# A change to a kernel

A Trainium2 kernel in raw Bass. Each change is traced through the code before it is run; then its result is given, and at the end why.

## The inputs

From the reference program:

~~~python
kernel_name = 'mk_adaln_ffn_d4_seqx_r8_6ba9fa'
~~~

The reference program's inputs, by name, type and shape:

~~~text
x: float32 [64, 32, 128]
cond_8: float32 [64, 8]
L0_cond_weight: float32 [8, 128, 128]
L0_cond_mask: float32 [128, 128]
L0_cond_bias: float32 [128]
L0_ffn_Wg: float32 [8, 128]
L0_ffn_ln_scale: float32 [8, 128]
L0_ffn_ln_bias: float32 [8, 128]
L0_ffn_W1: float32 [8, 128, 32]
L0_ffn_b1: float32 [8, 32]
L0_ffn_W2: float32 [8, 32, 128]
L0_ffn_b2: float32 [8, 128]
L1_cond_skill_gate: float32 [8, 128, 512]
L1_cond_skill_up: float32 [8, 128, 512]
L1_cond_skill_down: float32 [8, 512, 128]
L1_cond_shared_gate: float32 [128, 512]
L1_cond_shared_up: float32 [128, 512]
L1_cond_shared_down: float32 [512, 128]
L1_ffn_gate_w: float32 [128, 32]
L1_ffn_shared_gate_w: float32 [128, 256]
L1_ffn_shared_up_w: float32 [128, 256]
L1_ffn_shared_down_w: float32 [256, 128]
L1_ffn_routed_gate_w: float32 [32, 128, 256]
L1_ffn_routed_up_w: float32 [32, 128, 256]
L1_ffn_routed_down_w: float32 [32, 256, 128]
L2_cond_W_base: float32 [128, 128]
L2_cond_b_base: float32 [128]
L2_cond_As: float32 [8, 16, 128]
L2_cond_Bs: float32 [8, 128, 16]
L2_ffn_weight: float32 [128, 128]
L2_ffn_ln_gamma: float32 [128]
L2_ffn_ln_beta: float32 [128]
L3_cond_W_up: float32 [8, 256, 128]
L3_cond_b_up: float32 [8, 256]
L3_cond_W_gate: float32 [8, 256, 128]
L3_cond_b_gate: float32 [8, 256]
L3_cond_W_down: float32 [8, 128, 256]
L3_cond_b_down: float32 [8, 128]
L3_ffn_k0: bool [256, 512]
L3_ffn_k1: bool [512, 512]
L3_ffn_k2: bool [512, 128]
L3_ffn_s0: float32 []
L3_ffn_s1: float32 []
L3_ffn_s2: float32 []
~~~

## The kernel

This version passes the check below. Parts that the changes do not touch are left out, as marked.

~~~python
from contextlib import ExitStack
import numpy as np
import concourse.bass as bass
from concourse import mybir
F32 = mybir.dt.float32
F32R = mybir.dt.float32r
BF16 = mybir.dt.bfloat16
I32 = mybir.dt.int32
U8 = mybir.dt.uint8
ALU = mybir.AluOpType
ACT = mybir.ActivationFunctionType
AX_X = mybir.AxisListType.X
P = 128
NSEQ, SEQ = 64, 32
NTOK = NSEQ * SEQ
NT = NTOK // P
SPT = P // SEQ
CH = 512
NC = NTOK // CH
TPC = CH // P
E = 8
H0 = 32
I1 = 512
EF, IF = 32, 256
# ... lines 25 to 27 left out
def worst_groups(rows, experts, size):
    return (rows + experts * (size - 1)) // size
G1 = worst_groups(2 * NSEQ, E, SPT)
GF = worst_groups(NTOK, EF, P)
# ... lines 32 to 38 left out
def f32_constants():
    p = np.arange(P)[:, None]
    q = np.arange(P)[None, :]
    return {
# ... lines 43 to 47 left out
        "place": np.tile(np.arange(SPT * G1)[None, :], (P, 1)),
        "group": np.tile(np.arange(max(G1, GF, G3))[None, :], (P, 1)),
        "steps_seq": np.tile(SPT * np.arange(NSEQ // SPT)[None, :], (P, 1)),
        "steps_tile": np.tile(P * np.arange(NT)[None, :], (P, 1)),
        "rev": np.tile(EF - np.arange(EF)[None, :], (P, 1)),
# ... lines 53 to 57 left out
        "inner": np.tile((np.arange(EF * NT)[None, :] % NT != 0), (P, 1)),
    }
def bf16_constants():
    p = np.arange(P)[:, None]
    q = np.arange(P)[None, :]
    return {
        "ident": (p == q),
        "before": (p < q),
        "ones": np.ones((P, P)),
        "quad": np.concatenate([(q // SEQ == r) & (p >= 0) for r in range(SPT)], 1),
        "pair": np.concatenate([p * (q // SEQ == r) for r in range(SPT)], 1),
        "spread": np.repeat(np.arange(E)[None, :] == p, H0, 1),
    }
def packed(parts, dtype):
    at, where = 0, {}
    for name, a in parts.items():
        where[name] = (at, a.shape[1])
        at += a.shape[1]
    return np.ascontiguousarray(np.concatenate([np.asarray(a, np.float32) for a in parts.values()], 1)).astype(dtype), where
def constants():
    return packed(f32_constants(), np.float32), packed(bf16_constants(), mybir.dt.np(BF16))
class Lane:
    def __init__(self, sem):
        self.sem, self.count, self.todo, self.passed = sem, 0, [], {}
    def do(self, make, *waits):
        self.wait(*waits)
        self.count += 1
        self.todo.append(lambda e: make(e).then_inc(self.sem, 1))
        return (self.sem, self.count)
    def go(self, make, *waits):
        self.wait(*waits)
        self.todo.append(make)
    def wait(self, *waits):
        for w in waits:
            if w is None:
                continue
            if isinstance(w, list):
                self.wait(*w)
                continue
            sem, value = w
            if self.passed.get(id(sem), 0) < value:
                self.passed[id(sem)] = value
                self.todo.append(lambda e, sem=sem, value=value: e.wait_ge(sem, value))
    def last(self):
        return (self.sem, self.count) if self.count else None
    def play(self, e):
        for make in self.todo:
            make(e)
class Arrivals:
    def __init__(self, sem):
        self.sem, self.count = sem, 0
    def dma(self, lane, make, *waits):
        lane.wait(*waits)
        self.count += 16
        lane.todo.append(lambda e: make(e).then_inc(self.sem, 16))
        return (self.sem, self.count)
def bc(ap, n):
    return ap.unsqueeze(2).broadcast_to([ap.shape[0], ap.shape[1], n])
def bm(ap, m):
    return ap.unsqueeze(1).broadcast_to([ap.shape[0], m, ap.shape[1]])
def split(ap, m):
    return ap.rearrange("p (m n) -> p m n", m=m)
def tiles_of(ap):
    return ap.rearrange("(t p) d -> p t d", p=P)
def run(steps):
    last = None
    for last in steps:
        pass
    return last
def last_of(steps):
    last = None
    for last in steps:
        yield
    return last
def interleave(chains, first):
    chains, now = list(zip(chains, first)), 0
    while chains:
        chains = [(c, at) for c, at in chains if now < at or next(c, run) is not run]
        now += 1
class Core:
    pass
def start(nc, ctx, A, out, where32, where16):
    core = Core()
    core.nc, core.ctx, core.A, core.out = nc, ctx, A, out
    core.where32, core.where16 = where32, where16
    core.pe, core.act, core.dve, core.pool, core.sp = (
        Lane(semaphore(core, "done_" + n)) for n in ("pe", "act", "dve", "pool", "sp"))
    core.arrivals = {}
    memory(core)
    return core
def semaphore(core, name):
    return core.ctx.enter_context(core.nc.semaphore(name))
def arrival(core, name):
    if name not in core.arrivals:
        core.arrivals[name] = Arrivals(semaphore(core, "moved_" + name))
    return core.arrivals[name]
def move(core, lane, name, to, of, *waits):
    return arrival(core, name).dma(lane, lambda e: e.dma_start(to, of), *waits)
def gather(core, name, to, of, index, *waits):
    at = bass.IndirectOffsetOnAxis(index, 0)
    return arrival(core, name).dma(core.pool, lambda e: e.indirect_dma_start(to, None, of, at), *waits)
def scatter(core, name, to, index, of, *waits):
    at = bass.IndirectOffsetOnAxis(index, 0)
    return arrival(core, name).dma(core.pool, lambda e: e.indirect_dma_start(to, at, of, None), *waits)
def memory(core):
# ... lines 163 to 165 left out
    core.ctx.enter_context(nc.sbuf_tensor("arena", [P, (nc.sbuf_bytes_remaining - 128) // 4], F32))
    size_of = {F32: 4, F32R: 4, BF16: 2, I32: 4, U8: 1}
    top = [base]
    def put(name, shape, dt=F32, at=top):
        tensor = nc.alloc_sbuf_tensor_at(name, shape, dt, offset=at[0])
        at[0] += -(-int(np.prod(shape[1:])) * size_of[dt] // 32) * 32
        return tensor
    core.cst = put("cst", [P, sum(n for _, n in core.where32.values())])
    core.csb = put("csb", [P, sum(n for _, n in core.where16.values())], BF16)
    core.x_tok = put("x_tok", [P, NT, P])
    core.mix = put("mix", [P, NT, P])
    core.xT = put("xT", [P, NTOK])
    core.small = put("small", [P, 1700])
    core.ints = put("ints", [P, 4 * G1 + 4 * NT + GF + 2 * G3 + 16], I32)
    core.hotb1 = put("hotb1", [P, E], BF16)
    core.hotb3 = put("hotb3", [P, E], BF16)
    core.at1 = put("at1", [P, SPT * G1], BF16)
    core.at3 = put("at3", [P, SPT * G3], BF16)
    core.rows = put("rows", [P, 4, P])
    core.rowsT = put("rowsT", [P, 2, P])
    core.gated = put("gated", [P, 2, I1])
    core.hid = put("hid", [P, 2, I1])
    core.hidT = put("hidT", [P, 2, I1])
    core.chosen = put("chosen", [P, 2, 2, CH])
    core.result = put("result", [P, 3, P])
    feed = top[0]
    core.w1f = put("w1f", [P, (EF + 1) * W1F])
    core.late = -(-(top[0] + (E + 1) * W1C * 4 - end) // (W1F * 4))
    mixture = top[0] - core.late * W1F * 4
    top = [mixture]
    core.w1c = put("w1c", [P, (E + 1) * W1C], at=top)
    assert top[0] <= end and core.late > 0
    at = [feed]
    core.l0w = put("l0w", [P, (E + 1) * P], at=at)
    core.maskT = core.l0w[:, E * P:]
    core.cond_all = put("cond_all", [P, E * NSEQ], at=at)
    core.scaled = put("scaled", [P, 2, E, CH], at=at)
    core.l0p = put("l0p", [P, L0P], at=at)
    core.w10, core.w20 = core.l0p[:, 0:E * H0], split(core.l0p[:, E * H0:E * H0 + 2 * P], 2)
    core.lnsT, core.wg0, core.b10, core.l0b = (core.l0p[:, L0P - b:L0P - a] for a, b in (
        (E + 3, 3 * E + 3), (3, E + 3), (1, 3), (0, 1)))
    core.b10s = put("b10s", [P, 2], at=at)
    core.w10s = put("w10s", [P, E * H0], at=at)
    core.w10b = put("w10b", [P, E * H0], at=at)
    core.b20 = put("b20", [E, 3 * P], at=at)
    core.b20p = put("b20p", [E, 3 * P], BF16, at=at)
    core.oh0 = put("oh0", [P, NT * E], BF16, at=at)
    core.ohT = put("ohT", [E, NTOK], BF16, at=at)
    core.h0 = put("h0", [P, 2, NTOK], at=at)
    core.yT = put("yT", [P, NTOK], at=at)
    core.xhat = put("xhat", [P, NT, P], at=at)
    assert at[0] <= mixture, (at[0], mixture)
    core.bhi = put("bhi", [P, 2, 4 * CH], F32R, at=[mixture])
    core.blo = put("blo", [P, 2, 4 * CH], F32R, at=[mixture + 8 * CH * 4])
    at = [mixture + core.late * W1F * 4]
    core.w3c = put("w3c", [P, E * W3C], at=at)
    tokens = [at[0]]
    core.counts, core.running, core.compared = (
        put(name, [P, NT * EF], at=tokens) for name in ("counts", "running", "compared"))
    core.hotF = put("hotF", [P, NT * EF], BF16, at=tokens)
    core.bias3 = put("bias3", [3, E * W3C], BF16, at=at)
    assert tokens[0] <= at[0]
    core.adaT = put("adaT", [P, P], at=at)
    core.wbT = put("wbT", [P, P], at=at)
    core.adbT = put("adbT", [P, P], at=at)
    core.bb2 = put("bb2", [P, P], at=at)
    core.lng2 = put("lng2", [P, 2], at=at)
    core.wraw = put("wraw", [P, P], at=at)
    core.wq = put("wq", [P, P], at=at)
    core.s3 = put("s3", [P, 3], at=at)
    assert at[0] <= end, (at[0], end)
    at = [feed]
    core.b3 = put("b3", [E, B3C], at=at)
    core.b3rest = put("b3rest", [E, 2 * B3C], at=at)
    core.b3p = put("b3p", [E, 3 * B3C], BF16, at=at)
    core.hsT = put("hsT", [P, 2, CH], at=at)
    core.z2 = put("z2", [P, 2, CH], at=at)
    core.kraw = put("kraw", [P, 2 * F3 + 4 * F3 + 4 * P], U8, at=at)
    core.kf = put("kf", [P, 2 * F3], at=at)
    core.w3a = put("w3a", [P, F3], F32R, at=at)
    core.w3b = put("w3b", [P, 4 * F3], F32R, at=at)
    core.w3d = put("w3d", [P, 4 * P], F32R, at=at)
    core.uhi = put("uhi", [P, 2, CH], F32R, at=at)
    core.ulo = put("ulo", [P, 2, CH], F32R, at=at)
    core.hf = put("hf", [P, 2, CH], at=at)
    core.ahi = put("ahi", [P, 2, 4 * CH], F32R, at=at)
    core.alo = put("alo", [P, 2, 4 * CH], F32R, at=at)
    assert at[0] <= mixture, (at[0], mixture)
    core.bank = [core.ctx.enter_context(nc.psum_tensor(f"bank{i}", [P, CH], F32)) for i in range(8)]
    core.freed = [None] * 8
    core.small_at = core.ints_at = 0
    core.rows_free, core.rowsT_free, core.result_sent = [None] * 4, [None] * 2, [None] * 3
    core.gated_free, core.hid_free, core.hidT_free = [None] * 2, [None] * 2, [None] * 2
    def dram(name, n):
        return nc.dram_tensor(name, [n, P], F32).ap()
    core.x1_rows = dram("x1_rows", NTOK)
    core.mix1_rows = dram("mix1_rows", SPILL1 + P * G1)
    core.sorted_rows = dram("sorted_rows", P * GF)
    core.ffn1_rows = dram("ffn1_rows", P * GF)
    core.x3_rows = dram("x3_rows", NTOK)
    core.mix3_rows = dram("mix3_rows", P * G3)
def c32(core, name, rows=P):
    at, n = core.where32[name]
    return core.cst[0:rows, at:at + n]
def c16(core, name, rows=P):
    at, n = core.where16[name]
    return core.csb[0:rows, at:at + n]
def some(core, n):
    core.small_at += n
    assert core.small_at <= core.small.shape[1], core.small_at
    return core.small[:, core.small_at - n:core.small_at]
def some_ints(core, n):
    core.ints_at += n
    assert core.ints_at <= core.ints.shape[1], core.ints_at
    return core.ints[:, core.ints_at - n:core.ints_at]
def first_loads(core):
    A, sp, act = core.A, core.sp, core.act
    core.got_maps = move(core, act, "l0w", core.l0w[:, :], A["l0w"])
    core.got_xT = [move(core, sp if c % 2 == 0 else act, f"xT_{c}", core.xT[:, c * CH:(c + 1) * CH], A["xT"][:, c * CH:(c + 1) * CH])
                   for c in range(1)]
    core.got_cond_all = move(core, sp, "cond_all", core.cond_all[:, :], A["cond_all"].partition_broadcast(P))
    core.cond2 = some(core, E)
    core.got_cond = [move(core, sp, "cond_a", core.cond2[0:NSEQ, :], A["cond"]),
                     move(core, sp, "cond_b", core.cond2[NSEQ:P, :], A["cond"])]
    core.got0 = move(core, act, "l0p", core.l0p[:, :], A["l0p"])
    core.got_xT += [move(core, sp if c % 2 == 0 else act, f"xT_{c}", core.xT[:, c * CH:(c + 1) * CH], A["xT"][:, c * CH:(c + 1) * CH])
                    for c in range(1, NC)]
    core.got_b20 = move(core, act, "b20", core.b20[:, 0:P], A["b20"])
    core.got_csb = move(core, act, "csb", core.csb[:, :], A["csb"])
    core.got_cst = move(core, sp, "cst", core.cst[:, :], A["cst"])
    core.condT, core.gate_w = some(core, NSEQ), some(core, EF)
# ... lines 297 to 306 left out
    core.rows_free[0] = core.zeroed
def first_max(core, logits, m, n, best, tmp, hot, *waits):
    dve, top = core.dve, some(core, m)
    s = dve.do(lambda e: e.tensor_reduce(best, logits, AX_X, ALU.max), *waits)
    yield
    s = dve.do(lambda e: e.tensor_tensor(tmp, logits, bc(best, n), ALU.is_ge), s)
    yield
    s = dve.do(lambda e: e.tensor_tensor(tmp, tmp, bm(c32(core, "rev")[:, 0:n], m), ALU.mult), s)
    yield
    s = dve.do(lambda e: e.tensor_reduce(top, tmp, AX_X, ALU.max), s)
    yield
    yield dve.do(lambda e: e.tensor_tensor(hot, tmp, bc(top, n), ALU.is_equal), s)
def mean_rstd(core, stats, n, eps, *waits):
    dve = core.dve
# ... lines 321 to 331 left out
def bf16_parts(core, x, parts, rest, *waits):
    dve, n = core.dve, x.shape[-1]
    s = dve.do(lambda e: e.tensor_copy(parts[:, 0:n], x), *waits)
    s = dve.do(lambda e: e.tensor_tensor(rest[:, 0:n], x, parts[:, 0:n], ALU.subtract), s)
    s = dve.do(lambda e: e.tensor_copy(parts[:, n:2 * n], rest[:, 0:n]), s)
    s = dve.do(lambda e: e.tensor_tensor(rest[:, n:2 * n], rest[:, 0:n], parts[:, n:2 * n], ALU.subtract), s)
    return dve.do(lambda e: e.tensor_copy(parts[:, 2 * n:3 * n], rest[:, n:2 * n]), s)
def products(core, make, n, *waits):
    core.pe.wait(*waits)
    for i in range(n - 1):
        core.pe.go(lambda e, i=i: make(e, i))
    return core.pe.do(lambda e: make(e, n - 1))
def transposes(core, k, of, *waits):
    return products(core, lambda e, t: e.transpose(core.bank[k][:, t * P:(t + 1) * P], of(t), c32(core, "ident")),
                    TPC, *waits)
def choose(core):
# ... lines 348 to 380 left out
    core.have_pairs = dve.do(lambda e: e.tensor_scalar(core.hfirst, hot1, first, None, ALU.mult))
def route(core, hot, hotb, at, groups, columns, weights, absent):
    dve = core.dve
    b, k = core.bank[7], 7
    s = dve.do(lambda e: e.tensor_copy(hotb[:, :], hot), core.have_pairs)
    yield
    m = products(core, lambda e, i: e.matmul(b[:, i * E:(i + 1) * E], c16(core, ("before", "ones")[i]), hotb[:, :],
# ... lines 388 to 397 left out
    yield
    s = dve.do(lambda e: e.tensor_tensor(pos, pos, hot, ALU.mult), s)
    s = dve.do(lambda e: e.tensor_reduce(place, pos, AX_X, ALU.add), s)
    if absent:
# ... lines 402 to 445 left out
def route_mixtures(core):
# ... lines 447 to 458 left out
    core.have_back3 = core.freed[7] = core.dve.do(lambda e: e.tensor_scalar(
        core.back3, core.bank[7][:, 0:NT], float(SEQ), c32(core, "within"), ALU.mult, ALU.add), m)
def layer0(core, routing, following):
    pe, act, dve, pool = core.pe, core.act, core.dve, core.pool
    yT, bank, freed = core.yT, core.bank, core.freed
# ... lines 464 to 469 left out
    def first_matrices():
        have_w10s = pool.do(lambda e: e.tensor_tensor(split(core.w10s[:, :], E), split(core.w10, E), bc(core.lnsT[:, 0:E], H0), ALU.mult), core.got0)
        s = pool.do(lambda e: e.tensor_tensor(split(core.w10b[:, :], E), split(core.w10, E), bc(core.lnsT[:, E:2 * E], H0), ALU.mult))
        m = products(core, lambda e, h: e.matmul(bank[6][:, h:h + 1], core.w10b[:, h * P:(h + 1) * P], c32(core, "ones")[:, 0:1],
                                                 start=True, stop=True), 2, s, core.got_cst, freed[6])
        freed[6] = dve.do(lambda e: e.tensor_tensor(core.b10s[:, :], core.b10, bank[6][:, 0:2], ALU.add), m, core.got0)
        ready["first"] = [have_w10s, freed[6]]
        ready["b20"] = bf16_parts(core, core.b20[:, 0:P], core.b20p, core.b20[:, P:3 * P], core.got_b20)
    have_yT = []
    have_scaled = {}
    def scalings():
        for c in range(NC):
            for g in range(E):
                if c == 0:
                    w = core.l0w[:, g * P:(g + 1) * P]
                    dve.do(lambda e, w=w: e.tensor_tensor(w, w, core.maskT, ALU.mult), core.got_maps)
                have_scaled[c, g] = dve.do(lambda e, g=g, c=c: e.tensor_tensor(
                    split(core.scaled[:, c % 2, g, :], nseq), split(core.xT[:, c * CH:(c + 1) * CH], nseq),
                    bc(core.cond_all[:, g * NSEQ + c * nseq:g * NSEQ + (c + 1) * nseq], SEQ), ALU.mult),
                    core.got_xT[c], core.got_cond_all, scaled_free[c % 2])
                if g % 2:
                    yield
# ... lines 492 to 504 left out
    def chunk(c):
# ... lines 506 to 518 left out
        tmp = some(core, TPC * E)
        hot = run(first_max(core, split(bank[b2][:, 0:TPC * E], TPC), TPC, E, best[:, c * TPC:(c + 1) * TPC], split(tmp, TPC), split(oh0, TPC), have_lg))
        freed[b2] = hot
        for t in range(TPC):
            s = dve.do(lambda e, t=t: e.tensor_scalar(
                core.xhat[:, tiles[t], :], bank[b1][:, t * P:(t + 1) * P], minus[:, t:t + 1], rstd[:, t:t + 1], ALU.add, ALU.mult), ok)
        freed[b1] = s
        yield
        half = bank[b2][0:E, 0:CH // 2].bitcast(BF16)
        m = products(core, lambda e, t: e.transpose(half[:, t * P:(t + 1) * P], oh0[:, t * E:(t + 1) * E], c16(core, "ident")),
                     TPC, hot, core.got_csb, freed[b2])
        have_ohT = freed[b2] = act.do(lambda e: e.activation(core.ohT[:, cols], half, ACT.Copy), m)
        m = transposes(core, b3, lambda t: core.xhat[:, tiles[t], :], s, freed[b3])
        have_xhT = freed[b3] = act.do(lambda e: e.activation(core.xT[:, cols], bank[b3][:, :], ACT.Copy), m)
        yield
        for h, k, k2 in ((0, b0, b2), (1, b3, b1)):
            m = products(core, lambda e, _, h=h, k=k: e.matmul(bank[k][:, :], core.w10s[:, h * P:(h + 1) * P], core.xT[:, cols],
                                                               start=True, stop=True), 1, have_xhT, ready["first"], freed[k])
            m2 = products(core, lambda e, _, h=h, k2=k2: e.matmul(
                bank[k2][:, :], core.csb[0:E, spread + h * P:spread + (h + 1) * P], core.ohT[:, cols],
                start=True, stop=True), 1, have_ohT, freed[k2])
            freed[k] = act.do(lambda e, h=h, k=k: e.activation(
                core.gated[:, h, :], bank[k][:, :], ACT.Gelu, bias=core.b10s[:, h:h + 1], scale=1.0), m, ready["first"], gated_free[h])
            have_h = freed[k2] = gated_free[h] = dve.do(lambda e, h=h, k2=k2: e.tensor_tensor(
                core.h0[:, h, cols], core.gated[:, h, :], bank[k2][:, :], ALU.mult), freed[k], m2)
        yield
        def product(e, n):
            t, n = divmod(n, 5)
            j = tiles[t]
            to = bank[b1][:, t * P:(t + 1) * P]
            if n < 2:
                return e.matmul(to, core.h0[:, n, j * P:(j + 1) * P], core.w20[:, n, :], start=n == 0, stop=False)
            return e.matmul(to, core.ohT[:, j * P:(j + 1) * P], core.b20p[:, (n - 2) * P:(n - 1) * P], start=False, stop=n == 4)
        m = products(core, product, 5 * TPC, have_h, ready["b20"], freed[b1])
        rows = core.x_tok[:, c * TPC:(c + 1) * TPC, :]
        s = core.have_x1[c] = freed[b1] = dve.do(lambda e: e.tensor_tensor(rows, rows, split(bank[b1][:, :], TPC), ALU.add), m, core.got_x)
        core.kept_x1 = move(core, core.sp, "x1_rows", tiles_of(core.x1_rows)[:, c * TPC:(c + 1) * TPC, :], rows, s)
    per = E // 2
    last = 2 + per * NC
    interleave([scalings(), maps(), routing, *(chunk(c) for c in range(NC)), routing, following],
               first=[0, 2, 1, *(2 + per * (c + 1) for c in range(NC)), 1, last])
def experts(core, n, item):
    pe, act, dve, bank, freed = core.pe, core.act, core.dve, core.bank, core.freed
    items, state = [], [dict() for _ in range(n)]
    rowsT_free, gated_free, hid_free, hidT_free = core.rowsT_free, core.gated_free, core.hid_free, core.hidT_free
    def turn(i):
        items.append(item(i))
        it, s = items[i], state[i]
        if "turned" in it:
            s["xT"], s["have_xT"] = it["turned"]
            return
        rows, have = it["rows"]
        m = products(core, lambda e, _: e.transpose(bank[6][:, 0:P], rows, c32(core, "ident")), 1, have, core.freed[6])
        if "slot" in it:
            core.rows_free[it["slot"]] = m
        s["xT"] = core.rowsT[:, i % 2, :]
        s["have_xT"] = freed[6] = dve.do(lambda e: e.tensor_copy(s["xT"], bank[6][:, 0:P]), m, rowsT_free[i % 2])
    def first_products(i):
        it, s = items[i], state[i]
        width, bias = it["width"], it.get("bias")
        g = i % 2
        u, up_at = (g + 2, 0) if width == I1 else (g, width)
        reg = s["first"] = {}
        if not isinstance(it["first"], int):
            column, have = it["first"]
            pe.wait(have)
            pe.go(lambda e: reg.setdefault("v", e.value_load(column, min_val=0, max_val=it["most"])))
        else:
            reg["v"] = it["first"]
        pe.wait(it.get("have_w"), s["have_xT"], freed[g], freed[u])
        if width == I1:
            pe.go(lambda e: e.matmul(bank[g][:, :], s["xT"], it["w"][:, bass.ds(reg["v"], CH)], start=True, stop=True))
            s["gu"] = pe.do(lambda e: e.matmul(bank[u][:, :], s["xT"], it["w"][:, bass.ds(reg["v"] + CH, CH)], start=True, stop=True))
        else:
            if bias is not None:
                pe.go(lambda e: e.matmul(bank[g][:, :], c16(core, "ones")[0:3, :], bias[:, bass.ds(reg["v"], CH)], start=True, stop=False))
            s["gu"] = pe.do(lambda e: e.matmul(bank[g][:, :], s["xT"], it["w"][:, bass.ds(reg["v"], CH)], start=bias is None, stop=True))
        rowsT_free[i % 2] = s["gu"]
        a = act.do(lambda e: e.activation(core.gated[:, i % 2, 0:width], bank[g][:, 0:width], it["func"]), s["gu"], gated_free[i % 2])
        d = dve.do(lambda e: e.tensor_tensor(core.hid[:, i % 2, 0:width], core.gated[:, i % 2, 0:width],
                                             bank[u][:, up_at:up_at + width], ALU.mult), a, hid_free[i % 2])
        gated_free[i % 2] = freed[u] = s["have_hid"] = d
        if g != u:
            freed[g] = a
    def turn_hidden(i):
        s, k, width = state[i], 4 + i % 2, items[i]["width"]
        m = products(core, lambda e, b: e.transpose(bank[k][:, b * P:(b + 1) * P], core.hid[:, i % 2, b * P:(b + 1) * P], c32(core, "ident")),
                     width // P, s["have_hid"], core.freed[k])
        hid_free[i % 2] = m
        s["have_hidT"] = freed[k] = act.do(lambda e: e.activation(core.hidT[:, i % 2, 0:width], bank[k][:, 0:width], ACT.Copy), m, hidT_free[i % 2])
    def second_products(i):
        it, s = items[i], state[i]
        v, width, bias = s["first"], it["width"], it.get("bias")
        to = bank[7][:, 0:P]
        pe.wait(s["have_hidT"], freed[7])
        if bias is not None:
            pe.go(lambda e: e.matmul(to, c16(core, "ones")[0:3, :], bias[:, bass.ds(v["v"] + 2 * width, P)], start=True, stop=False))
        for b in range(width // P):
            s["y"] = pe.do(lambda e, b=b: e.matmul(to, core.hidT[:, i % 2, b * P:(b + 1) * P],
                                                   it["w"][:, bass.ds(v["v"] + 2 * width + b * P, P)],
                                                   start=b == 0 and bias is None, stop=b == width // P - 1))
        hidT_free[i % 2] = s["y"]
        freed[7] = it["sink"](to, s["y"])
    turn(0)
    for i in range(n + 2):
        if i + 1 < n:
            turn(i + 1)
        if i < n:
            first_products(i)
        if 0 <= i - 2 < n:
            second_products(i - 2)
        if 0 <= i - 1 < n:
            turn_hidden(i - 1)
        yield i
def gathered(core, source, route, g, *waits):
    slot = g % 4
    have = gather(core, f"rows_{slot}", core.rows[:, slot, :], source, route["src"][:, g:g + 1],
                       route["have_src"], core.rows_free[slot], *waits)
    return core.rows[:, slot, :], have
def layer1(core):
    pe, act, dve = core.pe, core.act, core.dve
    core.got_w1f, core.have_mixT, have_mix, fetched = [], [None] * NC, [None] * NT, {}
    ahead = NT // 2
    ffn = NT + G1
    groups = ffn + NT
    def mixture_item(i):
        if ahead <= i < ahead + G1:
            g, r = i - ahead, core.route1
            def send(y, m):
                slot = g % 3
                s = dve.do(lambda e: e.tensor_scalar(core.result[:, slot, :], y, r["scale"][:, g:g + 1], None, ALU.mult),
                           m, core.result_sent[slot], r["have_dst"])
                core.result_sent[slot] = scatter(core, f"scattered_{slot}", core.mix1_rows, r["dst"][:, g:g + 1], core.result[:, slot, :], s)
                return s
            return dict(width=I1, func=ACT.Gelu_apprx_tanh, rows=fetched[g], first=(r["first"][0:1, g:g + 1], r["have_first"]), most=(E - 1) * W1C, w=core.w1c[:, W1C:],
                        have_w=[core.got_w1c[e] for e in range(1, E + 1)], sink=send, slot=g % 4)
        j = i if i < ahead else i - G1
        def keep(y, m):
            have_mix[j] = dve.do(lambda e: e.tensor_copy(core.mix[:, j, :], y), m)
            return have_mix[j]
        return dict(width=I1, func=ACT.Gelu_apprx_tanh, rows=(core.x_tok[:, j, :], core.have_x1[j // TPC]), first=0, w=core.w1c, have_w=core.got_w1c[0], sink=keep)
    def ffn_item(i):
        if i < NT:
            def add(y, m):
                return dve.do(lambda e: e.tensor_tensor(core.x_tok[:, i, :], core.x_tok[:, i, :], y, ALU.add), m, core.kept_x1)
            return dict(width=IF, func=ACT.Silu, turned=(core.xT[:, i * P:(i + 1) * P], core.have_mixT[i // TPC]), first=0, w=core.w1f,
                        have_w=core.got_w1f[0], sink=add)
        g = i - NT
        def send(y, m):
            slot = g % 3
            s = dve.do(lambda e: e.tensor_copy(core.result[:, slot, :], y), m, core.result_sent[slot])
            core.result_sent[slot] = move(core, core.sp, f"sent_{slot}", core.ffn1_rows[g * P:(g + 1) * P], core.result[:, slot, :], s)
            return s
        return dict(width=IF, func=ACT.Silu, rows=fetched[g], first=(core.firstF[0:1, g:g + 1], core.have_firstF), most=(EF - 1) * W1F,
                    w=core.w1f[:, W1F:], have_w=core.got_routed, sink=send, slot=g % 4)
    chosen_free = [None] * 2
    def load(c):
        return [move(core, core.sp, f"chosen_{k}_{c % 2}", split(core.chosen[:, c % 2, k, :], TPC),
                     tiles_of(core.mix1_rows[k * NTOK + c * CH:k * NTOK + (c + 1) * CH]), chosen_free[c % 2], core.result_sent)
                for k in range(2)]
    def add(c, got):
        part = core.mix[:, c * TPC:(c + 1) * TPC, :]
        s = dve.do(lambda e: e.tensor_tensor(part, part, split(core.chosen[:, c % 2, 0, :], TPC), ALU.add), got, have_mix[c * TPC:(c + 1) * TPC])
        chosen_free[c % 2] = dve.do(lambda e: e.tensor_tensor(part, part, split(core.chosen[:, c % 2, 1, :], TPC), ALU.add), s)
        return chosen_free[c % 2]
    def turn(c, s):
        k = 4 + c % 2
        m = transposes(core, k, lambda t: core.mix[:, c * TPC + t, :], s, core.freed[k])
        core.have_mixT[c] = core.freed[k] = act.do(lambda e: e.activation(core.xT[:, c * CH:(c + 1) * CH], core.bank[k][:, :], ACT.Copy), m)
    def sums():
        got = [load(0), load(1)]
        yield
        yield
        for c in range(2):
            s = add(c, got[c])
            got.append(load(c + 2))
            yield
            turn(c, s)
            yield
        for c in range(2, NC):
            while have_mix[c * TPC + TPC - 1] is None:
                yield
            s = add(c, got[c])
            yield
            turn(c, s)
    summing, routing = sums(), route_tokens(core)
    for i in experts(core, groups + GF, lambda i: mixture_item(i) if i < ffn else ffn_item(i - ffn)):
        if i == ahead - 4:
            core.layer0_done = [pe.last(), dve.last(), act.last()]
        g = i - (ahead - 4)
        if 0 <= g < G1:
            fetched[g] = gathered(core, core.x1_rows, core.route1, g, core.kept_x1)
        if 0 <= g < EF + 1 - core.late:
            core.got_w1f.append(move(core, core.sp, "w1f" if g else "w1f_shared", core.w1f[:, g * W1F:(g + 1) * W1F], core.A["w1f"][g], core.layer0_done))
        if i > ahead + G1 + 1:
            next(summing, None)
        if i == ffn + 2:
            core.mixture_done = [pe.last(), dve.last(), act.last()]
            run(summing)
            core.mix_turned = pe.last()
            layer1_weights(core)
        if i > ffn + 2:
            next(routing, None)
            next(routing, None)
        g = i - (groups - 4)
        if g == 0:
            run(routing)
        if 0 <= g < GF:
            slot = g % 4
            have = move(core, core.sp, f"sorted_{slot}", core.rows[:, slot, :], core.sorted_rows[g * P:(g + 1) * P], core.sorts, core.rows_free[slot])
            fetched[g] = (core.rows[:, slot, :], have)
        if i == groups:
            core.xT_free = pe.last()
        yield
    core.ffn1_sent = list(core.result_sent)
def layer1_weights(core):
    A, done = core.A, core.mixture_done
    for i in range(EF + 1 - core.late, EF + 1):
        late = move(core, core.act, "late", core.w1f[:, i * W1F:(i + 1) * W1F], A["w1f"][i], done)
    core.got_routed = [core.got_w1f[-1], late]
    core.got2 = [move(core, core.sp, "w2", to, of, done) for to, of in (
        (core.adaT[:, :], A["adaT"]), (core.wbT[:, :], A["wbT"]), (core.adbT[:, :], A["adbT"]),
        (core.bb2[:, :], A["bb2"].partition_broadcast(P)), (core.lng2[:, :], A["lng2"]), (core.wraw[:, :], A["wraw"]))][-1]
    core.got_s3 = [move(core, core.sp, "s3", core.s3[:, i:i + 1], A[f"s{i}"].partition_broadcast(P), done) for i in range(3)][-1]
    for i in range(E):
        core.got_w3c = move(core, core.sp, "w3c", core.w3c[:, i * W3C:(i + 1) * W3C], A["w3c"][i], done)
def route_tokens(core):
    dve, bank = core.dve, core.bank
    best, score = some(core, NT), some(core, NT)
    tmp, hotb = core.compared, core.hotF
    core.sorts = [None] * 4
    for a, b in ((0, NT - TPC), (NT - TPC, NT)):
        cols = slice(a * EF, b * EF)
        have_lg = products(core, lambda e, j, a=a: e.matmul(
            bank[3][:, (a + j) * EF:(a + j + 1) * EF], core.xT[:, (a + j) * P:(a + j + 1) * P], core.gate_w, start=True, stop=True),
            b - a, core.have_mixT[a // TPC:b // TPC], core.got_kept, core.freed[3])
        yield
        for hot in first_max(core, split(bank[3][:, cols], b - a), b - a, EF, best[:, a:b], split(tmp[:, cols], b - a),
                             split(hotb[:, cols], b - a), have_lg, core.mixture_done):
            yield
    core.freed[3] = hot
    s = core.act.do(lambda e: e.activation(score, best, ACT.Sigmoid), hot)
    before = products(core, lambda e, i: e.matmul(bank[3][:, :], c16(core, "before"), hotb[:, :], start=True, stop=True), 1, hot, core.freed[3])
    total = products(core, lambda e, i: e.matmul(bank[2][:, :], c16(core, "ones"), hotb[:, :], start=True, stop=True), 1, core.freed[2])
    for c in range(NC):
        part = core.mix[:, c * TPC:(c + 1) * TPC, :]
        have_rows = dve.do(lambda e, c=c, part=part: e.tensor_tensor(part, part, bc(score[:, c * TPC:(c + 1) * TPC], P), ALU.mult), s, core.mix_turned)
        yield
    tot, cum = core.counts, core.running
    s = dve.do(lambda e: e.tensor_copy(split(tot[:, :], EF).rearrange("p e j -> p j e"), split(bank[2][:, :], NT)), total)
    core.freed[2] = s
    yield
    s = dve.do(lambda e: e.tensor_tensor_scan(cum[:, :], c32(core, "inner"), tot[:, :], 0.0, ALU.mult, ALU.add), s)
    yield
    counts = split(cum[:, :], EF)[:, :, NT - 1]
    n = core.where32["steps_tile"][1]
    ngroups, upto, start = some(core, EF), some(core, EF), some(core, EF)
    a = dve.do(lambda e: e.tensor_tensor(split(tmp[:, :], EF), bc(counts, n), bm(c32(core, "steps_tile"), EF), ALU.is_gt), s)
    b = dve.do(lambda e: e.tensor_tensor(tot[:, :], cum[:, :], tot[:, :], ALU.subtract), s)
    yield
    a = dve.do(lambda e: e.tensor_reduce(ngroups, split(tmp[:, :], EF), AX_X, ALU.add), a)
    a = dve.do(lambda e: e.tensor_tensor_scan(upto, c32(core, "ones")[:, 0:EF], ngroups, 0.0, ALU.mult, ALU.add), a)
    a = dve.do(lambda e: e.tensor_tensor(start, upto, ngroups, ALU.subtract), a)
    yield
    a = dve.do(lambda e: e.scalar_tensor_tensor(split(tot[:, :], EF), bc(start, NT), float(P), split(tot[:, :], EF), ALU.mult, ALU.add), a, b)
    yield
    a = dve.do(lambda e: e.tensor_tensor(split(cum[:, :], NT), split(tot[:, :], EF).rearrange("p e j -> p j e"), split(bank[3][:, :], NT), ALU.add), a, before)
    core.freed[3] = a
    yield
    a = dve.do(lambda e: e.tensor_tensor(cum[:, :], cum[:, :], hotb[:, :], ALU.mult), a)
    place, core.placeF = some(core, NT), some_ints(core, NT)
    a = dve.do(lambda e: e.tensor_reduce(place, split(cum[:, :], NT), AX_X, ALU.add), a)
    a = core.have_placeF = dve.do(lambda e: e.tensor_copy(core.placeF, place), a)
    for j in range(NT):
        core.sorted = scatter(core, f"sort_{j % 4}", core.sorted_rows, core.placeF[:, j:j + 1], core.mix[:, j, :], a, have_rows, core.zeroed)
        core.sorts[j % 4] = core.sorted
    yield
    core.firstF = some_ints(core, GF)
    expert = some(core, GF)
    at = 0
    while at < GF:
        m = min(NT, GF - at)
        past = tmp[:, 0:m * EF]
        a = dve.do(lambda e, at=at, m=m, past=past: e.tensor_tensor(
            split(past, m), bm(upto, m), bc(c32(core, "group")[:, at:at + m], EF), ALU.is_le), a)
        a = dve.do(lambda e, at=at, m=m, past=past: e.tensor_reduce(expert[:, at:at + m], split(past, m), AX_X, ALU.add), a)
        at += m
        yield
    a = dve.do(lambda e: e.tensor_scalar(expert, expert, float(EF - 1), float(W1F), ALU.min, ALU.mult), a)
    core.have_firstF = dve.do(lambda e: e.tensor_copy(core.firstF, expert), a)
def layer2(core):
    A, pe, act, dve, bank, freed = core.A, core.pe, core.act, core.dve, core.bank, core.freed
    done = [pe.last(), dve.last(), act.last()]
    core.got_k = [move(core, core.sp, "k", core.kraw[:, at:at + n], A[name], done) for name, at, n in (
        ("k0", 0, 2 * F3), ("k1", 2 * F3, 4 * F3), ("k2", 6 * F3, 4 * P))][-1]
    got_b3 = move(core, core.sp, "b3", core.b3[:, :], A["b3"], done)
    s = bf16_parts(core, core.b3[:, :], core.b3p, core.b3rest, got_b3)
    for part in range(3):
        for i in range(E):
            core.have_bias3 = move(core, core.sp, "bias3", core.bias3[part:part + 1, i * W3C:i * W3C + B3C],
                                        core.b3p[i:i + 1, part * B3C:(part + 1) * B3C], s, core.dve.last())
    wx, absw, beta, inv = some(core, NSEQ), some(core, 1), some(core, 1), some(core, 1)
    m = products(core, lambda e, i: e.matmul(bank[7][:, 0:NSEQ], c32(core, "rank_up", E), core.condT[0:E, :],
                                              start=True, stop=True), 1, core.got_kept, core.freed[7])
    s = freed[7] = dve.do(lambda e: e.tensor_scalar(wx, bank[7][:, 0:NSEQ], 2.0, None, ALU.mult), m)
    have_wx = s
    s = dve.do(lambda e: e.tensor_reduce(absw, core.wraw[:, :], AX_X, ALU.add, apply_absolute_value=True), core.got2)
    m = products(core, lambda e, i: e.matmul(bank[7][:, 0:1], c32(core, "ones"), absw, start=True, stop=True), 1, s, core.freed[7])
    have_beta = freed[7] = dve.do(lambda e: e.tensor_scalar(beta, bank[7][:, 0:1], 1.0 / (P * P), None, ALU.mult), m)
    s = dve.do(lambda e: e.tensor_scalar(inv, beta, 1e-5, None, ALU.add), have_beta)
    s = dve.do(lambda e: e.reciprocal(inv, inv), s)
    magic = 1.5 * 2.0 ** 23
    s = dve.do(lambda e: e.tensor_scalar(core.wq[:, :], core.wraw[:, :], inv, magic, ALU.mult, ALU.add), s)
    s = dve.do(lambda e: e.tensor_scalar(core.wq[:, :], core.wq[:, :], magic, -1.0, ALU.subtract, ALU.max), s)
    have_wq = dve.do(lambda e: e.tensor_scalar(core.wq[:, :], core.wq[:, :], 1.0, None, ALU.min), s)
    y = [core.gated, core.hid]
    peak = some(core, NC)
    y_free = [None] * 2
    core.have_x2 = []
    xnT = core.mix[:, :, :].rearrange("p a b -> p (a b)")
    have_xn = []
    stats = some(core, 6 * NT)
    z_free = [None] * 2
    hs_free = [None] * 2
    have_rows = [None] * NC
    def bring(c):
        have_rows[c] = [gather(core, f"back_{c * TPC + t}", y[c % 2][:, 0, t * P:(t + 1) * P], core.ffn1_rows,
                                    core.placeF[:, c * TPC + t:c * TPC + t + 1], core.ffn1_sent, done, y_free[c % 2], core.have_placeF)
                        for t in range(TPC)]
    def chunk(c):
        i = c % 2
        cols = slice(c * CH, (c + 1) * CH)
        rows = core.x_tok[:, c * TPC:(c + 1) * TPC, :]
        s = y_free[i] = dve.do(lambda e: e.tensor_tensor(rows, rows, split(y[i][:, 0, :], TPC), ALU.add), have_rows[c])
        if c + 2 < NC:
            bring(c + 2)
        m = transposes(core, i, lambda t: core.x_tok[:, c * TPC + t, :], s, core.freed[i])
        have_xT = freed[i] = act.do(lambda e: e.activation(core.xT[:, cols], bank[i][:, :], ACT.Copy), m, core.xT_free)
        yield
        m = products(core, lambda e, _: e.matmul(bank[2 + i][:, :], core.adaT[:, :], core.xT[:, cols], start=True, stop=True), 1, have_xT, core.got2, core.freed[2 + i])
        nseq = CH // SEQ
        have_hs = freed[2 + i] = dve.do(lambda e: e.tensor_tensor(
            split(core.hsT[:, i, :], nseq), split(bank[2 + i][:, :], nseq), bc(wx[:, c * nseq:(c + 1) * nseq], SEQ), ALU.mult),
            m, have_wx, hs_free[i])
        yield
        def product(e, n):
            t, n = divmod(n, 2)
            to = bank[4 + i][:, t * P:(t + 1) * P]
            if n == 0:
                return e.matmul(to, core.xT[:, (c * TPC + t) * P:(c * TPC + t + 1) * P], core.wbT[:, :], start=True, stop=False)
            return e.matmul(to, core.hsT[:, i, t * P:(t + 1) * P], core.adbT[:, :], start=False, stop=True)
        m = hs_free[i] = products(core, product, 2 * TPC, have_hs, core.freed[4 + i])
        z2 = core.z2[:, i, :]
        s = freed[4 + i] = dve.do(lambda e: e.tensor_tensor(
            split(z2, TPC), split(bank[4 + i][:, :], TPC), bm(core.bb2[:, :], TPC), ALU.add), m, z_free[i])
        for t in range(TPC):
            j = c * TPC + t
            dve.do(lambda e, t=t, j=j: e.bn_stats(stats[:, 6 * j:6 * j + 6], z2[:, t * P:(t + 1) * P]), s)
        ok, minus, rstd = mean_rstd(core, stats[:, 6 * c * TPC:6 * (c + 1) * TPC], TPC, 1e-3, dve.last())
        yield
        for t in range(TPC):
            tile = z2[:, t * P:(t + 1) * P]
            s = dve.do(lambda e, t=t, tile=tile: e.tensor_scalar(tile, tile, minus[:, t:t + 1], rstd[:, t:t + 1], ALU.add, ALU.mult), ok)
        m = z_free[i] = transposes(core, 6 + i, lambda t: z2[:, t * P:(t + 1) * P], s, core.freed[6 + i])
        s = freed[6 + i] = act.do(lambda e: e.activation(
            xnT[:, cols], bank[6 + i][:, :], ACT.Identity, bias=core.lng2[:, 1:2], scale=core.lng2[:, 0:1]), m, core.sorts)
        yield
        have_xn.append(dve.do(lambda e: e.tensor_reduce(peak[:, c:c + 1], xnT[:, cols], AX_X, ALU.max, apply_absolute_value=True), s))
    bring(0)
    bring(1)
    interleave([chunk(c) for c in range(NC)], first=[0, 2, 4, 6])
    core.xT_free = pe.last()
    top, topr, gmax, ginv, back = some(core, 1), some(core, 1), some(core, 1), some(core, 1), some(core, 1)
    s = dve.do(lambda e: e.tensor_reduce(top, peak, AX_X, ALU.max), have_xn)
    m = products(core, lambda e, i: e.transpose(bank[6][0:1, 0:P], top, c32(core, "ident")), 1, s, core.freed[6])
    s = freed[6] = dve.do(lambda e: e.tensor_reduce(topr[0:1, :], bank[6][0:1, 0:P], AX_X, ALU.max), m)
    m = products(core, lambda e, i: e.matmul(bank[6][:, 0:1], c32(core, "ones")[0:1, :], topr[0:1, :], start=True, stop=True), 1, s, core.freed[6])
    s = freed[6] = dve.do(lambda e: e.tensor_copy(gmax, bank[6][:, 0:1]), m)
    a = dve.do(lambda e: e.reciprocal(ginv, gmax), s)
    b = dve.do(lambda e: e.scalar_tensor_tensor(back, gmax, 1.0 / 128.0, beta, ALU.mult, ALU.mult), s, have_beta)
    a = dve.do(lambda e: e.tensor_scalar(ginv, ginv, 128.0, None, ALU.mult), a)
    most = float(np.float32(128.0 - 1e-5))
    for c in range(NC):
        cols = slice(c * CH, (c + 1) * CH)
        s = dve.do(lambda e, cols=cols: e.tensor_scalar(xnT[:, cols], xnT[:, cols], ginv, most, ALU.mult, ALU.min), a, have_xn)
        s = dve.do(lambda e, cols=cols: e.tensor_scalar(xnT[:, cols], xnT[:, cols], -most, None, ALU.max), s)
        k = c % 2
        m = products(core, lambda e, t, c=c, k=k: e.matmul(
            bank[k][:, t * P:(t + 1) * P], xnT[:, (c * TPC + t) * P:(c * TPC + t + 1) * P], core.wq[:, :], start=True, stop=True), TPC, s, have_wq, core.freed[k])
        rows = core.x_tok[:, c * TPC:(c + 1) * TPC, :]
        s = freed[k] = dve.do(lambda e, k=k, rows=rows: e.scalar_tensor_tensor(rows, split(bank[k][:, :], TPC), back, rows, ALU.mult, ALU.add), m, b)
        core.have_x2.append(s)
        core.kept_x3 = move(core, core.sp, "x3_rows", tiles_of(core.x3_rows)[:, c * TPC:(c + 1) * TPC, :], rows, s)
    core.mix_free = pe.last()
def signs(core):
    dve, kf = core.dve, core.kf
    s = dve.do(lambda e: e.tensor_scalar(kf[:, :], core.kraw[:, 0:2 * F3], 2.0, None, ALU.mult), core.got_k)
    yield
    dve.do(lambda e: e.tensor_tensor(core.w3a[:, :], kf[:, 0:F3], kf[:, F3:2 * F3], ALU.subtract), s)
    yield
    for i in range(4):
        dve.do(lambda e, i=i: e.tensor_scalar(core.w3b[:, i * F3:(i + 1) * F3], core.kraw[:, (2 + i) * F3:(3 + i) * F3],
                                              2.0, -1.0, ALU.mult, ALU.add))
        yield
    dve.do(lambda e: e.tensor_scalar(core.w3d[:, :], core.kraw[:, 6 * F3:], 2.0, -1.0, ALU.mult, ALU.add))
    yield
    core.have_signs = dve.do(lambda e: e.tensor_scalar(core.s3[:, 1:3], core.s3[:, 1:3], 2.0, None, ALU.mult), core.got_s3)
def layer3_mixture(core):
    r, fetched = core.route3, {}
    making = signs(core)
    def item(g):
        def send(y, m):
            slot = g % 3
            s = core.dve.do(lambda e: e.tensor_copy(core.result[:, slot, :], y), m, core.result_sent[slot])
            core.result_sent[slot] = move(core, core.sp, f"sent_{slot}", core.mix3_rows[g * P:(g + 1) * P], core.result[:, slot, :], s)
            return s
        return dict(width=I3, func=ACT.Silu, bias=core.bias3, rows=fetched[g], first=(r["first"][0:1, g:g + 1], r["have_first"]), most=(E - 1) * W3C, w=core.w3c,
                    have_w=[core.got_w3c, core.have_bias3], sink=send, slot=g % 4)
    def fetch(g):
        if g < G3:
            fetched[g] = gathered(core, core.x3_rows, r, g, core.kept_x3)
    for g in range(4):
        fetch(g)
    for i in experts(core, G3, item):
        fetch(i + 4)
        next(making, None)
    run(making)
    core.mixture3_sent = list(core.result_sent)
def layer3_ffn(core):
    pe, act, dve, bank, freed = core.pe, core.act, core.dve, core.bank, core.freed
    u = core.mix
    got = [gather(core, f"back_{j}", u[:, j, :], core.mix3_rows, core.back3[:, j:j + 1], core.mixture3_sent, core.have_back3, core.mix_free) for j in range(NT)]
    hf_free, ahi_free = [None] * 2, [None] * 2
    count = [0]
    used = [0]
    def next_bank():
        used[0] += 1
        return used[0] % 6
    u_free = [None] * 2
    done = [pe.last(), dve.last(), act.last()]
    have_u = [None] * NC
# ... lines 960 to 963 left out
    def halves_of(to_hi, to_lo, k, m, scale, *waits):
        i = count[0] % 2
        count[0] += 1
        h = act.do(lambda e: e.activation(to_hi, bank[k][:, :], ACT.Relu, scale=scale), m, *waits)
        f = act.do(lambda e: e.activation(core.hf[:, i, :], bank[k][:, :], ACT.Relu, scale=scale), hf_free[i])
        freed[k] = f
        hf_free[i] = dve.do(lambda e: e.tensor_tensor(to_lo, core.hf[:, i, :], to_hi.bitcast(F32), ALU.subtract), f, *waits)
        return hf_free[i]
    def input_(c):
        k = next_bank()
        m = transposes(core, k, lambda t: u[:, c * TPC + t, :], got[c * TPC:(c + 1) * TPC], core.freed[k])
        h = act.do(lambda e: e.activation(core.uhi[:, c % 2, :], bank[k][:, :], ACT.Copy), m, u_free[c % 2])
        have_u[c] = freed[k] = dve.do(lambda e: e.tensor_tensor(core.ulo[:, c % 2, :], bank[k][:, :], core.uhi[:, c % 2, :].bitcast(F32), ALU.subtract), h)
    def first(c):
        for f in range(4):
            k = next_bank()
            m = products(core, lambda e, i, f=f, k=k: e.matmul(
                bank[k][:, :], core.w3a[:, f * P:(f + 1) * P], (core.uhi, core.ulo)[i][:, c % 2, :], start=i == 0, stop=i == 1),
                2, have_u[c], core.have_signs, core.freed[k])
            at = slice(f * CH, (f + 1) * CH)
            have_a[c][f] = halves_of(core.ahi[:, c % 2, at], core.alo[:, c % 2, at], k, m, core.s3[:, 0:1], a_free[c % 2])
        u_free[c % 2] = pe.last()
    def second(c):
        for f in range(4):
            k = next_bank()
            def product(e, i, f=f, k=k):
                b, half = divmod(i, 2)
                return e.matmul(bank[k][:, :], core.w3b[:, b * F3 + f * P:b * F3 + (f + 1) * P],
                                (core.ahi, core.alo)[half][:, c % 2, b * CH:(b + 1) * CH], start=i == 0, stop=i == 7)
            m = products(core, product, 8, have_a[c], core.freed[k])
            at = slice(f * CH, (f + 1) * CH)
            have_b[c][f] = halves_of(bhi[:, c % 2, at], blo[:, c % 2, at], k, m, core.s3[:, 1:2], b_free[c % 2])
        a_free[c % 2] = pe.last()
    def third(c):
        k = 6 + c % 2
        def product(e, i):
            t, n = divmod(i, 8)
            b, half = divmod(n, 2)
            return e.matmul(bank[k][:, t * P:(t + 1) * P], (bhi, blo)[half][:, c % 2, b * CH + t * P:b * CH + (t + 1) * P],
                            core.w3d[:, b * P:(b + 1) * P], start=n == 0, stop=n == 7)
        m = b_free[c % 2] = products(core, product, 8 * TPC, have_b[c], core.freed[k])
        rows = core.x_tok[:, c * TPC:(c + 1) * TPC, :]
        s = freed[k] = dve.do(lambda e: e.scalar_tensor_tensor(rows, split(bank[k][:, :], TPC), core.s3[:, 2:3], rows, ALU.mult, ALU.add), m, core.kept_x3)
        core.stored = move(core, core.sp, "out", tiles_of(core.out)[:, c * TPC:(c + 1) * TPC, :], rows, s)
# ... lines 1008 to 1033 left out
    def get(n):
        return np.asarray(x[n])
    def side(blocks):
        a = blocks.reshape(*blocks.shape[:-2], -1, P, blocks.shape[-1])
        return np.moveaxis(a, -3, -2).reshape(*blocks.shape[:-2], P, -1)
    def turned(a):
        return np.swapaxes(a, -1, -2)
# ... lines 1041 to 1071 left out
def kernel(**inputs):
    import concourse.bacc as bacc
    from concourse.bass_utils import run_bass_kernel_spmd
    arrays, where32, where16 = laid_out(inputs)
    nc = bacc.Bacc("TRN2", target_bir_lowering=False, num_devices=1)
    A = {n: nc.dram_tensor(f"in_{n}", a.shape, mybir.dt.from_np(a.dtype), kind="ExternalInput").ap()
         for n, a in arrays.items()}
    out = nc.dram_tensor("out_x", (NTOK, P), F32, kind="ExternalOutput").ap()
    build(nc, A, out, where32, where16)
    result = run_bass_kernel_spmd(nc, [{f"in_{n}": a for n, a in arrays.items()}], core_ids=[0]).results[0]["out_x"]
    return result.reshape(NSEQ, SEQ, P)
~~~

## The check

Each version is built for the chip and then run in the instruction-level simulator with its race detector on. The run must end, and the outputs must be finite and agree with the reference within bounds. A version can fail by a data race, a semaphore race, a deadlock, NaN or inf, wrong values, a read of memory that it has not written, or a refusal by the build. The simulator fills memory that was never written with NaN and refuses most reads of bytes that still belong to an earlier tile.

## Change 1, to the kernel above

~~~diff
--- before.py
+++ after.py
@@ -718,8 +718,8 @@
             core.mix_turned = pe.last()
             layer1_weights(core)
         if i > ffn + 2:
-            next(routing, None)
-            next(routing, None)
+            for _ in range(4):
+                next(routing, None)
         g = i - (groups - 4)
         if g == 0:
             run(routing)
@@ -756,7 +756,7 @@
         for hot in first_max(core, split(bank[3][:, cols], b - a), b - a, EF, best[:, a:b], split(tmp[:, cols], b - a),
                              split(hotb[:, cols], b - a), have_lg, core.mixture_done):
             yield
-    core.freed[3] = hot
+        core.freed[3] = hot
     s = core.act.do(lambda e: e.activation(score, best, ACT.Sigmoid), hot)
     before = products(core, lambda e, i: e.matmul(bank[3][:, :], c16(core, "before"), hotb[:, :], start=True, stop=True), 1, hot, core.freed[3])
     total = products(core, lambda e, i: e.matmul(bank[2][:, :], c16(core, "ones"), hotb[:, :], start=True, stop=True), 1, core.freed[2])
~~~

### Trace

1. Hunk one: in `layer1`, for `i > ffn + 2`, the generator `routing` advances four steps per trip instead of two. It only moves where its instructions sit among the expert instructions. It touches banks 2 and 3, `best`, `score`, `compared`, `hotF`, `counts`, `running`, `core.mix`, and the `sort_*` semaphores.
   Hunk two: `core.freed[3] = hot` moves into the loop over the two token ranges, so the second range waits on the first one's last DVE step.

2. Trip counts. GF = (2048 + 32·127)//128 = 47, so the closing `while` yields three times. Each range yields 1 + 5, so 12 for two; the `have_rows` loop 4; the steps from `tot` to the bank 3 add 6; the scatters 1; the while 3: 26 in all. At two per trip, trips ffn+3 to ffn+12 make 20 steps and `run(routing)` at groups−4 = ffn+12 finishes. At four per trip, the seventh trip, i = ffn+9, exhausts it; later `next(routing, None)` calls return None and `run(routing)` finds nothing.

3. Does an earlier start read a Python value that is still None? The first step is still at i = ffn+3, and at ffn+2 `run(summing)` has run, so every `have_mixT[c]` is set. `core.mixture_done` and `core.mix_turned` are set in that same branch. `core.sorts` is filled before its use at groups−4, as before. Nothing is missing.

4. Value of `hot` in the new place. `first_max` yields bare values four times and then `yield dve.do(... hot ...)`. After the inner loop `hot` is therefore the pair (DVE semaphore, count), not None. The assignment is inside the outer `for a, b`, after the inner loop, so `freed[3]` holds a real count.

5. Bank 3 with ranges (0,12) and (12,16). Range one has PE write columns 0..383, and DVE reads them in `tensor_reduce` and the `is_ge` step. Range two has PE write columns 384..511 of the same bank. The PSUM page of the Trainium skill says a TensorE write against a VectorE read in one bank and quadrant collides even at disjoint columns. Can they overlap now that the emission is denser? The second `products(...)` receives `core.freed[3]`, which is range one's `hot`. That step follows both readers through the chain `s`, each waiting on its predecessor's completion. The hazard is shut by the moved line itself. Clearing bits by `start=True` does not change columns 0..383.

6. After the loop, `before` rewrites all 512 columns and waits on `hot` of range two and on `freed[3]`, the same pair. DVE's final bank 3 read waits on `before`, and `freed[3] = a` follows. Bank 2: `total` waits on `freed[2]`, left by the last wide mixture item's DVE multiply. FFN items have width 256, so `u = g` and only banks 0 and 1 serve first products; turns and second products use 4 to 7. No expert instruction interleaved into the routing touches banks 2 or 3.

7. Could the new PE wait make a cycle? At trip ffn+4 (the seventh step) PE gains a wait on `hot`, which was emitted earlier in that same advance of steps. DVE instructions ahead of `hot` wait only on counts already emitted, and PE instructions ahead likewise. Every wait names an earlier emission, so taking instructions in emission order always leaves one able to run. Denser routing may stall PE, but cannot block it for ever.

8. `core.mix` scaling is emitted sooner relative to the FFN. Its readers before that are the transposes in `turn`; the multiply waits `core.mix_turned`. Its last writers, the DVE adds, precede those transposes by `s`. FFN items read `core.xT` and `x_tok`, not `core.mix`. The scatters wait on `a`, `have_rows` and `core.zeroed`. Ordered on explicit counts throughout.

9. Scratch in the late region: the first DVE write to `compared` carries `core.mixture_done`; later writes to `counts` and `running` come after that wait on the same lane. `hotb` is overwritten by nobody before `before` and `total` read it in routing; the `cum * hotb` step only reads. `tmp` is reused by the group counts after `ngroups` was reduced, chained by `a`. The `some` and `some_ints` totals are unchanged.

10. Consumers: sorted-row loads still wait `core.sorts`, whose four final counts cover four scatters each; expert offsets wait `core.have_firstF`. Both exist before item NT is built. `build` and `memory` are partly unseen, but neither hunk relies on them.

11. Weighing: the riskiest access is PE's second write into bank 3 beside DVE's reads, ordered by the moved `core.freed[3] = hot`. No fault was met; the forecast is a pass.

Verdict before the run: it passes the check (chance of passing: 95 in 100).

### Result

The version passed the check.

## Why change 1 passed

A near version failed with a data race:

~~~text
PsumBankConflict: PSUM bank conflict (core 0): PE WRITE(bank3) and the earlier DVE READ(bank3) both use PSUM bank 3, partitions 0-31, and nothing orders them: the earlier instruction is DVE instruction #391 and engine PE is only synchronized with DVE instructions through #390.
Prior Instruction I-2181 : DVE TensorReduce wait:S[done_dve]>=388 out=[dt.float32@small_54_set+892:[[1700, 128], [1, 12]]] in=[dt.float32@bank3_set:[[512, 128], [32, 12], [1, 32]]] op=AluOpType.max axis=AxisListType.X  update:S[done_dve]++1
[cut]
~~~

From that version to this one:

~~~diff
--- before.py
+++ after.py
@@ -757,5 +757,5 @@
                              split(hotb[:, cols], b - a), have_lg, core.mixture_done):
             yield
-    core.freed[3] = hot
+        core.freed[3] = hot
     s = core.act.do(lambda e: e.activation(score, best, ACT.Sigmoid), hot)
     before = products(core, lambda e, i: e.matmul(bank[3][:, :], c16(core, "before"), hotb[:, :], start=True, stop=True), 1, hot, core.freed[3])
~~~

The risky place is bank 3 in `route_tokens`. PE writes the first 12 tiles' logits, and DVE reads them in the `ALU.max` `tensor_reduce` and the `ALU.is_ge` step. PE then writes the second range into other columns of the same bank. `core.freed[3] = hot`, now inside the loop, makes the second `products` wait for the first range's last DVE step, after both reads.

The near version sets `freed[3]` only after the loop, so that write gets no such wait. The message shows it: PE is synchronized only through #390, while the reduce over `[1, 12]` results is #391.

With four steps per trip the second `products` is the seventh step, one trip after the reduce. PE's waits in that trip likely reach only DVE work emitted before the reduce (such as the `freed[7]` of an earlier sink). In the original kernel, two steps per trip put the seventh step three trips after the reduce; by then PE had waited on a sink emitted after both reads. Pace protected it there, not a line in `route_tokens`.

The deciding rule is in the message, and the Trainium skill's PSUM page agrees: different engines may not use one bank and quadrant at once, even at disjoint columns.

The trace in hindsight. The forecast was right, and step 5 decided it: the moved line orders PE's second write after DVE's reads. The near version's message confirms that hazard.

Two details are false. Step 6, "left by the last wide mixture item's DVE multiply": G1 is 38, so the wide items run 0 to 53; bank 2 serves even items, so item 52 leaves `freed[2]`, and item 53 uses bank 3. Step 9, "the first DVE write to `compared` carries `core.mixture_done`": that wait is on the preceding `tensor_reduce` into `best`; the write to `compared` follows on the same lane.

Step 2's counts, 26 yields and seven trips, recount correctly. The pass settles the deadlock doubt of step 7 in the simulator; a chip run is not run.

To carry over. When a change speeds up a generator interleaved with other work, check each reuse of a PSUM bank inside it for a wait of its own on the earlier readers, since the old spacing may have supplied the order through unrelated waits.
